# A change to a kernel

A Trainium2 kernel in raw Bass. Each change is traced through the code before it is run; then its result is given, and at the end why.

## The inputs

From the reference program:

~~~python
kernel_name = 'mk_prb_d1_jaxref_r2_8f5806'
_drawn_inputs = setup_inputs
def setup_inputs(seed: int=0):
    np.random.seed(seed)
    _w = jnp.asarray
    def _L0_attn_setup():
        import jax, jax.numpy as jnp
        import numpy as np
        D_MODEL = 512
        N_HEADS = 64
        D_HEAD = D_MODEL // N_HEADS
        B = 2
        S = 1024
        def _xavier(key, fan):
            lim = np.sqrt(6.0 / (2 * fan)).astype(np.float32)
            return jax.random.uniform(key, (fan, fan), dtype=jnp.float32, minval=-lim, maxval=lim)
        key = jax.random.key(seed)
        ks = jax.random.split(key, 9)
        blim = 1.0 / np.sqrt(D_MODEL)
        def bias(k):
            return jax.random.uniform(k, (D_MODEL,), dtype=jnp.float32, minval=-blim, maxval=blim)
        return {'x': jax.random.normal(ks[0], (B, S, D_MODEL), dtype=jnp.float32), 'Wq': _xavier(ks[1], D_MODEL), 'bq': bias(ks[2]), 'Wk': _xavier(ks[3], D_MODEL), 'bk': bias(ks[4]), 'Wv': _xavier(ks[5], D_MODEL), 'bv': bias(ks[6]), 'Wo': _xavier(ks[7], D_MODEL), 'bo': jnp.zeros((D_MODEL,), dtype=jnp.float32), 'beta': jnp.zeros((1,), dtype=jnp.float32)}
    _L0_attn_in = _L0_attn_setup()
    def _L0_ffn_setup():
        import jax, jax.numpy as jnp
        import numpy as np
        FP8_MAX = 448.0
        key = jax.random.key(seed)
        k_x, k_w, k_b = jax.random.split(key, 3)
        B, S, IN, OUT = (4, 4096, 512, 512)
        x = jax.random.normal(k_x, (B, S, IN), dtype=jnp.float32)
        w_fp32 = jax.random.normal(k_w, (OUT, IN), dtype=jnp.float32)
        weight_fp8 = w_fp32.astype(jnp.float8_e4m3fn).astype(jnp.float32)
        bias = jax.random.normal(k_b, (OUT,), dtype=jnp.float32)
        input_scale = jnp.ones((1,), dtype=jnp.float32)
        weight_scale = jnp.ones((1,), dtype=jnp.float32)
        return {'x': x, 'weight_fp8': weight_fp8, 'bias': bias, 'input_scale': input_scale, 'weight_scale': weight_scale}
    _L0_ffn_in = _L0_ffn_setup()
    _d = {'L0_attn_x': _L0_attn_in['x'], 'L0_attn_Wq': _L0_attn_in['Wq'], 'L0_attn_bq': _L0_attn_in['bq'], 'L0_attn_Wk': _L0_attn_in['Wk'], 'L0_attn_bk': _L0_attn_in['bk'], 'L0_attn_Wv': _L0_attn_in['Wv'], 'L0_attn_bv': _L0_attn_in['bv'], 'L0_attn_Wo': _L0_attn_in['Wo'], 'L0_attn_bo': _L0_attn_in['bo'], 'L0_attn_beta': _L0_attn_in['beta'], 'L0_ffn_weight_fp8': _L0_ffn_in['weight_fp8'], 'L0_ffn_bias': _L0_ffn_in['bias'], 'L0_ffn_input_scale': _L0_ffn_in['input_scale'], 'L0_ffn_weight_scale': _L0_ffn_in['weight_scale']}
    _x0 = _d['L0_attn_x']
    _d['L0_attn_x'] = jax.random.normal(jax.random.fold_in(jax.random.key(seed), 1), (4, 2048, 512), dtype=_x0.dtype)
    del _x0
    return _d
def setup_inputs(seed=0):
    import zlib
    import numpy as np
    out = dict(_drawn_inputs(seed))
    spreads = {'L0_attn_bo': (0.0, 0.8)}
    factors = {'L0_attn_Wq': 8.0,
     'L0_attn_bq': 24.819,
     'L0_attn_Wk': 8.0,
     'L0_attn_bk': 27.858,
     'L0_attn_Wv': 8.0,
     'L0_attn_bv': 8.0,
     'L0_attn_Wo': 8.0}
    for name, (base, spread) in spreads.items():
        noise = np.random.default_rng([zlib.crc32(name.encode()), seed]).standard_normal(out[name].shape)
        drawn = base * np.exp(spread * noise) if base else spread * noise
        out[name] = jnp.asarray(drawn.astype(out[name].dtype))
    for name, factor in factors.items():
        out[name] = (out[name] * factor).astype(out[name].dtype)
    return out
~~~

## The kernel

This version passes the check below. Parts that the changes do not touch are left out, as marked.

~~~python
from contextlib import ExitStack
import numpy as np
import concourse.bass as bass
import concourse.mybir as mybir
F32 = mybir.dt.float32
F16 = mybir.dt.float16
I32 = mybir.dt.int32
ALU = mybir.AluOpType
ACT = mybir.ActivationFunctionType
AX = mybir.AxisListType
P = 128
SEQS = 4
TOK = P // SEQS
LEN = 2048
DM = 512
HEADS = 64
DH = DM // HEADS
J = 4
GP = 2
SP = 2
G = HEADS // J
KC = DM // P
# ... lines 23 to 25 left out
SLOTS = 4
VW = DH + 1
GW = SEQS * VW
# ... lines 29 to 37 left out
MATRICES = 5
MQ, MK, MV, MO, MF = range(MATRICES)
C_ID = 0
C_HEAD = C_ID + P
C_SEQ = C_HEAD + J
C_PAIR = C_SEQ + SEQS
C_TRI = C_PAIR + SP
C_ALL = C_TRI + TOK
class Step:
# ... lines 47 to 56 left out
    def parity(self):
        return self.off % 2
    @property
    def slot(self):
        return self.off % SLOTS
    @property
    def half(self):
# ... lines 64 to 67 left out
    def exists(self):
        return not isinstance(self.k, int) or 0 <= self.off < STEPS
    def after(self, n):
        return not isinstance(self.k, int) or self.off >= n
# ... lines 72 to 79 left out
def build(nc, x, wq, bq, wk, bk, wv, bv, wo, bo, beta, wf, bf, in_scale, w_scale, const, out):
    x_t = x.rearrange("b (t s) d -> t b s d", s=TOK)
    out_t = out.rearrange("b (t s) d -> t b s d", s=TOK)
    with ExitStack() as ctx:
        def sb(name, shape, dt=F32):
            return ctx.enter_context(nc.sbuf_tensor(name, shape, dt))
        def ps(name, cols):
            return ctx.enter_context(nc.psum_tensor(name, [P, cols], F32))
        def sem(name):
            return ctx.enter_context(nc.semaphore(name))
        cst = sb("cst", [P, C_ALL])
        ident = cst[:, C_ID:C_ID + P]
        head_mask = cst[:, C_HEAD:C_HEAD + J]
        seq_mask = cst[:, C_SEQ:C_SEQ + SEQS]
        pair_mask = cst[:, C_PAIR:C_PAIR + SP]
        tri = cst[:, C_TRI:C_TRI + TOK]
        w_hi = sb("w_hi", [P, MATRICES, KC, DM], F16)
        w_lo = sb("w_lo", [P, MATRICES, KC, DM], F16)
        w_own = [sb(f"w_own{n}", [P, KC, DM]) for n in range(3)]
# ... lines 99 to 134 left out
        xq = sb("xq", [P, SLOTS, KC, P], F16)
        q_max = sb("q_max", [P, HEADS])
        k_max = sb("k_max", [P, HEADS])
        k_sum = sb("k_sum", [P, HEADS])
        q_shift = sb("q_shift", [P, DM])
        k_shift = sb("k_shift", [P, DM])
        q_e = sb("q_e", [P, DM])
        k_e = sb("k_e", [P, 2, DM])
        vp = sb("vp", [P, 2, HEADS, VW])
        qT = sb("qT", [P, 2, G, TOK])
        kT = sb("kT", [P, G, TOK])
        k_pairs = w_own[1][:, :, :].rearrange("p (n c) (g s) -> p n (c g) s", n=2, s=TOK)\
            .rearrange("p n (g c) s -> p n g c s", c=SP)
# ... lines 148 to 155 stand in the diff
        ah = sb("ah", [P, J, P], F16)
        al = sb("al", [P, J, P], F16)
        o_sb = sb("o_sb", [P, 2, DM])
        w_nat = [None] * MATRICES
        w_nat[MK], w_nat[MQ], w_nat[MV] = (w[:, :, :] for w in w_own)
        w_nat[MF] = att[:, :, :, :, :].rearrange("p b g j s -> p (b g j s)").rearrange("p (c d) -> p c d", c=KC)
        w_nat[MO] = q_heads[:, 1].rearrange("p g j s -> p (g j s)").rearrange("p (c d) -> p c d", c=KC)
        wo_sorted = w_nat[MK]
        bv_sorted = o_sb[:, 0, :]
        q_ps = ps("q_ps", DM)
        k_ps = ps("k_ps", DM)
        vo_ps = ps("vo_ps", DM)
        t_ps = ps("t_ps", DM)
        s_ps = ps("s_ps", 2 * DM)
        a_ps = ps("a_ps", 2 * DM)
# ... lines 171 to 173 left out
        a_rows = a_view.rearrange("p n (l r) -> p n l r", l=GP)
        setup_banks = [b[:, n * DM:(n + 1) * DM] for b, n in
                       ((q_ps, 0), (k_ps, 0), (vo_ps, 0), (s_ps, 0), (s_ps, 1), (a_ps, 0), (a_ps, 1))]
        c_loaded, b_loaded, m_loaded = sem("c_loaded"), sem("b_loaded"), sem("m_loaded")
        w_loaded = [sem(f"w_loaded{n}") for n in range(MATRICES)]
        amax_ready, amax_shared = sem("amax_ready"), sem("amax_shared")
        chain = sem("chain")
        mult_ready, beta_exped, in_inv_ready = sem("mult_ready"), sem("beta_exped"), sem("in_inv_ready")
        wo_ordered, lo_summed, lo_shared = sem("wo_ordered"), sem("lo_summed"), sem("lo_shared")
        wt_done, wh_ready, wl_ready = sem("wt_done"), sem("wh_ready"), sem("wl_ready")
        bias_ready, obias_ready = sem("bias_ready"), sem("obias_ready")
        primed, oseed_ready = sem("primed"), sem("oseed_ready")
        kseed_ready, qseed_ready = sem("kseed_ready"), sem("qseed_ready")
        bvT_done, bvh_ready, bvl_ready = sem("bvT_done"), sem("bvh_ready"), sem("bvl_ready")
        bvo_done, fold_ready = sem("bvo_done"), sem("fold_ready")
        x_loaded = [sem(f"x_loaded{n}") for n in range(SLOTS)]
        r_loaded = [sem("r_loaded0"), sem("r_loaded1")]
        stored = [sem("stored0"), sem("stored1")]
        stats_ready, mv_ready, rstd_ready = sem("stats_ready"), sem("mv_ready"), sem("rstd_ready")
        var_ready, half_ready, guess_ready = sem("var_ready"), sem("half_ready"), sem("guess_ready")
        newton_const = sem("newton_const")
        newton_steps = sem("newton_steps")
        xn_ready, xh_ready, xl_ready = sem("xn_ready"), sem("xh_ready"), sem("xl_ready")
        x_turned, xq_turned = sem("x_turned"), sem("xq_turned")
        y_ready, yexp_ready, magic_ready = sem("y_ready"), sem("yexp_ready"), sem("magic_ready")
        ysum_ready, yround_ready, xq_ready = sem("ysum_ready"), sem("yround_ready"), sem("xq_ready")
        q_done, k_done, v_done = sem("q_done"), sem("k_done"), sem("v_done")
        qmax_ready, qshift_ready, qe_ready = sem("qmax_ready"), sem("qshift_ready"), sem("qe_ready")
# ... lines 202 to 209 stand in the diff
        strun_ready, stseqs_ready = sem("strun_ready"), sem("stseqs_ready")
        a_done, rec_ready, an_ready = sem("a_done"), sem("rec_ready"), sem("an_ready")
        aT_done, ah_ready, al_ready = sem("aT_done"), sem("ah_ready"), sem("al_ready")
        dve_waited, pe_waited = sem("dve_waited"), sem("pe_waited")
        f_done, o_done, o_ready = sem("f_done"), sem("o_done"), sem("o_ready")
        block = ctx.enter_context(nc.Block())
        weights = [wq, wk, wv, wo, wf]
        turn = [MK, MQ, MV, MF, MO]
        chunks = MATRICES * KC
        qkv_chunks = 3 * KC
# ... lines 220 to 233 left out
        def _(sp):
            def load_x(t):
                if t.after(SLOTS):
                    sp.wait_ge(xn_ready, (t - SLOTS + 1).n)
                sp.dma_start(x_in[:, t.slot, :], x_t[t.n]).then_inc(x_loaded[t.slot], 16)
            def move_v(t):
                sp.wait_ge(vp_ready, (t + 1).n)
                if t.after(2):
                    sp.wait_ge(a_done, (t - 1).n)
                for b in range(SEQS):
                    for gp in range(GP):
                        to = SP * gp + b % SP
                        sp.dma_start(v_groups[TOK * to:TOK * (to + 1), t.parity, to, b // SP],
                                     vp[TOK * b:TOK * (b + 1), t.parity, HEADS // GP * gp:HEADS // GP * (gp + 1)])\
                            .then_inc(v_moved[t.parity][b], 16)
            def turn_x(t):
                sp.wait_ge(xl_ready, (t + 1).n)
                if t.after(2):
                    sp.wait_ge(v_done, (t - 1).n)
                sp.dma_start_transpose(xT[:, t.parity].rearrange("p h c s -> p (h c) s"),
                                       x_split[:, :, :].rearrange("p h d -> p (h d)")).then_inc(x_turned, 16)
            def turn_xq(t):
                sp.wait_ge(xq_ready, (t + 1).n)
                if t.after(SLOTS):
                    sp.wait_ge(f_done, (t - SLOTS + 1).n)
                sp.dma_start_transpose(xq[:, t.slot, :, :], xq_rows[:, :]).then_inc(xq_turned, 16)
            def body(i):
# ... lines 261 to 269 left out
                if t.exists():
                    sp.wait_ge(o_ready, (t + 1).n)
                    sp.dma_start(out_t[t.n], o_sb[:, t.parity, :]).then_inc(stored[t.parity], 16)
                if i.exists():
                    sp.dma_start(x_res[:, i.parity, :], x_t[i.n]).then_inc(r_loaded[i.parity], 16)
# ... lines 275 to 286 left out
            sp.wait_ge(v_cleared, 2)
# ... lines 288 to 292 left out
        def _(pool):
            gp = nc.gpsimd
            gp.memset(three_halves[:, :], 1.5).then_inc(newton_const, 1)
            pool.wait_ge(newton_const, 1)
            def root(t):
                pool.wait_ge(guess_ready, (t + PAIR).half)
# ... lines 299 to 301 left out
                for n in range(NEWTON):
                    done = t.half * (4 * NEWTON - 1) + 4 * n
                    sq, half, plus, nxt = (newton[:, n, c, :] for c in range(4))
# ... lines 305 to 308 left out
                    gp.tensor_tensor(sq, r, r, ALU.mult).then_inc(newton_steps, 1)
                    pool.wait_ge(newton_steps, done + 1)
                    gp.tensor_tensor(half, sq, minus_half[:, :], ALU.mult).then_inc(newton_steps, 1)
                    pool.wait_ge(newton_steps, done + 2)
                    gp.tensor_tensor(plus, half, three_halves[:, :], ALU.add).then_inc(newton_steps, 1)
# ... lines 314 to 317 left out
            def low_input(t):
                pool.wait_ge(xh_ready, (t + 1).n)
                if t.after(1):
                    pool.wait_ge(x_turned, t.n * 16)
                gp.tensor_tensor(x_split[:, 1, :], xn[:, :], x_split[:, 0, :], ALU.subtract)\
                    .then_inc(xl_ready, 1)
            def rounding(t):
                pool.wait_ge(y_ready, (t + 1).n)
                pool.wait_ge(magic_ready, (t + 1).n)
                gp.tensor_tensor(y_sum[:, :], y[:, :], y_magic[:, :], ALU.add).then_inc(ysum_ready, 1)
                pool.wait_ge(ysum_ready, (t + 1).n)
                if t.after(1):
# ... lines 330 to 336 stand in the diff
                    root(i + PAIR)
                if (i + 1).exists():
# ... lines 339 to 344 stand in the diff
            pool.wait_ge(amax_ready, 3)
            gp.partition_all_reduce(amax_all[:, 0:MO], amax[:, 0:MO], P, bass.bass_isa.ReduceOp.max)\
                .then_inc(amax_shared, 1)
            pool.wait_ge(amax_ready, MATRICES)
            gp.partition_all_reduce(amax_all[:, MO:], amax[:, MO:], P, bass.bass_isa.ReduceOp.max)\
                .then_inc(amax_shared, 1)
            pool.wait_ge(b_loaded, 16 * 5)
            pool.wait_ge(mult_ready, 1)
            for m in (MK, MQ):
                gp.tensor_tensor(bias[:, m, :], bias[:, m, :],
                                 w_scale_up[:, m:m + 1].to_broadcast([P, DM]), ALU.mult)\
# ... lines 356 to 360 left out
            gp.tensor_tensor(bias[:, 3, :], bias[:, 3, :], bias[:, 4, :], ALU.add).then_inc(obias_ready, 1)
# ... lines 362 to 366 left out
        def _(act):
            sc = nc.scalar
            act.wait_ge(m_loaded, 48)
            sc.activation(exp_beta[:, :], scal[:, 0:1], ACT.Exp).then_inc(beta_exped, 1)
            act.wait_ge(in_inv_ready, 1)
            def high_input(t):
                act.wait_ge(xn_ready, (t + 1).n)
                if t.after(1):
                    act.wait_ge(x_turned, t.n * 16)
                sc.activation(x_split[:, 0, :], xn[:, :], ACT.Copy).then_inc(xh_ready, 1)
# ... lines 377 to 379 left out
                sc.activation(y[:, :], xn[:, :], ACT.Copy, scale=in_inv[:, :]).then_inc(y_ready, 1)
            def body(i, last_weights=None, fold=False):
                t = i - 2
                if t.exists():
                    if (t + 1).exists():
                        act.wait_ge(vp_ready, (t + 2).n)
                    else:
                        act.wait_ge(o_ready, t.n)
                    if t.off == 0 and isinstance(t.k, int):
                        act.wait_ge(fold_ready, 1)
                    sc.activation(vo_ps[:, :], bias[:, 3, :], ACT.Copy, scale=out_up[:, :])\
                        .then_inc(oseed_ready, 1)
                if (i + 1).exists():
                    high_input(i + 1)
                if i.exists():
                    act.wait_ge(kshift_ready, (i + 1).n)
                    if i.after(2):
                        act.wait_ge(state_done, (i - 1).n)
# ... lines 398 to 400 left out
                    if (i + 1).exists():
                        sc.activation(k_ps[:, :], bias[:, MK, :], ACT.Copy).then_inc(kseed_ready, 1)
                t = i - 2
                if t.exists():
                    act.wait_ge(aT_done, (t + 1).n)
                    if t.after(1):
                        act.wait_ge(o_done, t.n)
                    sc.activation(flat(ah[:, :, :]), t_ps[:, :], ACT.Copy).then_inc(ah_ready, 1)
                if fold:
                    act.wait_ge(bvT_done, 1)
                    sc.activation(flat(ah[:, :, :]), t_ps[:, :], ACT.Copy).then_inc(bvh_ready, 1)
                if last_weights:
                    last_weights()
                if i.exists():
# ... lines 415 to 417 left out
                    for c in range(SP):
                        last = sc.activation(k_pairs[:, i.parity, :, c, :], kT[:, :, :], ACT.Copy,
                                             scale=pair_mask[:, c:c + 1])
                    last.then_inc(kpairs_ready, 1)
                    act.wait_ge(qshift_ready, (i + 1).n)
                    if i.after(1):
                        act.wait_ge(qT_ready, i.n)
                    sc.activation(q_e[:, :], q_shift[:, :], ACT.Exp, scale=q_exp_scale[:, :])\
                        .then_inc(qe_ready, 1)
                    if (i + 1).exists():
                        sc.activation(q_ps[:, :], bias[:, MQ, :], ACT.Copy).then_inc(qseed_ready, 1)
                    act.wait_ge(qT_ready, (i + 1).n)
                    if i.after(2):
                        act.wait_ge(scores_done, (i - 1).n * 2)
                    for j in range(J):
                        last = sc.activation(q_heads[:, i.parity, :, j, :], qT[:, i.parity, :, :],
                                             ACT.Copy, scale=head_mask[:, j:j + 1])
                    last.then_inc(qheads_ready, 1)
# ... lines 436 to 447 stand in the diff
                    n = turn.index(m) * KC + c
                    act.wait_ge(wt_done, n + 1)
                    sc.activation(w_hi[:, m, c, :], bank_of(n), ACT.Copy,
                                  scale=w_mult[:, m:m + 1]).then_inc(wh_ready, 1)
            def late_weights():
                act.wait_ge(w_loaded[MO], 16)
                for oc in range(KC):
                    last = sc.activation(wo_sorted[:, oc, :].rearrange("p (u h r) -> p u h r", u=J, h=2),
                                         w_nat[MO][:, oc, :].rearrange("p (h u r) -> p u h r", u=J, h=2),
                                         ACT.Copy)
                last.then_inc(wo_ordered, 1)
# ... lines 459 to 461 left out
                act.wait_ge(wl_ready, chunks - KC)
# ... lines 463 to 465 left out
            act.wait_ge(w_loaded[MV], 16)
# ... lines 467 to 475 left out
            sc.activation(k_ps[:, :], bias[:, MK, :], ACT.Copy).then_inc(kseed_ready, 1)
            sc.activation(q_ps[:, :], bias[:, MQ, :], ACT.Copy).then_inc(qseed_ready, 1)
            body(Step(0, 0), last_weights=late_weights)
            body(Step(0, 1), fold=True)
            iterations(act, body, first=2)
        @block.vector
        def _(dve):
            links = [0]
            def link(instruction):
                instruction.then_inc(chain, 1)
# ... lines 486 to 492 stand in the diff
                v.bn_stats(stats[:, :], x_in[:, t.slot, :]).then_inc(stats_ready, 1)
                dve.wait_ge(stats_ready, (t + 1).n)
                dve.sem_inc(dve_waited, 1)
                v.bn_aggr(mv[:, t.slot, :], stats[:, :]).then_inc(mv_ready, 1)
                dve.wait_ge(mv_ready, (t + 1).n)
            def variances(t):
                pair = slice(t.slot, t.slot + PAIR)
                if t.after(PAIR):
                    dve.wait_ge(rstd_ready, t.half)
                v.tensor_scalar(var_e[:, :], mv[:, pair, 1], EPS, None, ALU.add).then_inc(var_ready, 1)
                v.tensor_scalar(minus_half[:, :], mv[:, pair, 1], EPS, -0.5, ALU.add, ALU.mult)
                dve.wait_ge(var_ready, (t + PAIR).half)
                v.tensor_scalar(shifted[:, :], var_e[:, :].bitcast(I32), 1, None,
                                ALU.logical_shift_right).then_inc(half_ready, 1)
                dve.wait_ge(half_ready, (t + PAIR).half)
                v.tensor_scalar(guess[:, :].bitcast(I32), shifted[:, :], -1, RSQRT_GUESS,
                                ALU.mult, ALU.add).then_inc(guess_ready, 1)
            def normalise(t):
                dve.wait_ge(rstd_ready, (t + PAIR).half)
# ... lines 512 to 514 left out
                v.tensor_scalar(xn[:, :], x_in[:, t.slot, :], mv[:, t.slot, 0:1],
                                rstd[:, t.slot:t.slot + 1], ALU.subtract, ALU.mult).then_inc(xn_ready, 1)
            def magic(t):
# ... lines 518 to 523 left out
                v.tensor_scalar(y_magic[:, :], y_exp[:, :], FP8_MIN_NORMAL, ROUND_TO_4_BITS,
                                ALU.max, ALU.mult).then_inc(magic_ready, 1)
            def quantise(t):
                dve.wait_ge(yround_ready, (t + 1).n)
                if t.after(1):
                    dve.wait_ge(xq_turned, t.n * 16)
                v.tensor_scalar(xq_rows[:, :], y_round[:, :], FP8_MAX, -FP8_MAX, ALU.min, ALU.max)\
                    .then_inc(xq_ready, 1)
            def shift(i, bank, done, mx, mx_ready, sh, sh_ready, exped):
                dve.wait_ge(done, (i + 1).n)
                v.tensor_reduce(mx[:, :], heads(bank[:, :]), AX.X, ALU.max).then_inc(mx_ready, 1)
                dve.wait_ge(mx_ready, (i + 1).n)
                if i.after(1):
                    dve.wait_ge(exped, i.n)
                v.tensor_tensor(heads(sh[:, :]), heads(bank[:, :]), per_head(mx[:, :]), ALU.subtract)\
# ... lines 539 to 548 stand in the diff
            def add_state(t):
# ... lines 550 to 557 stand in the diff
                                .rearrange("p g j s -> p (g j) s"),
                                s_ps[:, DM * (c % 2):DM * (c % 2 + 1)].rearrange("p (h s) -> p h s", s=TOK),
                                tri[:, None, :].to_broadcast([P, 4 * J, TOK]), ALU.mult)\
                    .then_inc(att_ready, 1)
            def normalise_attention(t):
                dve.wait_ge(a_done, (t + 1).n)
                for n in range(2):
                    a_n_ps = a_view[:, n, :].rearrange("p (m w) -> p m w", w=VW)
                    last = v.reciprocal(den_rec[:, n, :], a_n_ps[:, :, DH])
                last.then_inc(rec_ready, 1)
                dve.wait_ge(rec_ready, (t + 1).n)
                if t.after(1):
                    dve.wait_ge(aT_done, t.n)
                for n in range(2):
                    a_n_ps = a_view[:, n, :].rearrange("p (g b w) -> p g b w", b=SEQS, w=VW)
                    rec = den_rec[:, n, :].rearrange("p (g b) -> p g b", b=SEQS)
                    last = v.tensor_tensor(
                        a_n[:, :, n * G // 2:(n + 1) * G // 2, :].rearrange("p b g d -> p g b d"),
                        a_n_ps[:, :, :, 0:DH],
                        rec[:, :, :, None].to_broadcast([P, G // 2, SEQS, DH]), ALU.mult)
                last.then_inc(an_ready, 1)
            def key_sums(i):
# ... lines 580 to 583 left out
                if i.after(2):
                    dve.wait_ge(state_done, (i - 1).n)
                    for b in range(SEQS):
                        dve.wait_ge(v_moved[i.parity][b], i.half * 16 * GP)
# ... lines 588 to 590 left out
                if i.after(1):
                    dve.wait_ge(kpairs_ready, i.n)
                v.transpose(kT[:, :, :].rearrange("p g s -> p (g s)"), k_e[:, i.parity, :])\
                    .then_inc(kT_ready, 1)
            def output(t):
                dve.wait_ge(o_done, (t + 1).n)
                dve.wait_ge(r_loaded[t.parity], (t + 2).half * 16)
                if t.after(2):
                    dve.wait_ge(stored[t.parity], t.half * 16)
                v.scalar_tensor_tensor(o_sb[:, t.parity, :], vo_ps[:, :], out_dn[:, :],
                                       x_res[:, t.parity, :], ALU.mult, ALU.add).then_inc(o_ready, 1)
            def scale_values(i):
                dve.wait_ge(v_done, (i + 1).n)
                dve.wait_ge(krec_ready, (i + 1).n)
                v.tensor_tensor(vp[:, i.parity, :, 0:DH], heads(vo_ps[:, :]),
                                vp[:, i.parity, :, DH:VW].to_broadcast([P, HEADS, DH]), ALU.mult)\
# ... lines 607 to 612 stand in the diff
                    if i.after(1):
                        quantise(i)
                    shift(i, k_ps, k_done, k_max, kmax_ready, k_shift, kshift_ready, ke_ready)
# ... lines 616 to 621 stand in the diff
                        .then_inc(al_ready, 1)
                if fold:
                    dve.wait_ge(bvh_ready, 1)
                    v.tensor_tensor(flat(al[:, :, :]), t_ps[:, :], flat(ah[:, :, :]), ALU.subtract)\
                        .then_inc(bvl_ready, 1)
                if last_weights:
                    last_weights()
                if i.exists():
                    key_sums(i)
                    shift(i, q_ps, q_done, q_max, qmax_ready, q_shift, qshift_ready, qe_ready)
                if t.exists():
                    mask_scores(t, 2)
                    mask_scores(t, 3)
                if i.exists():
                    dve.wait_ge(qe_ready, (i + 1).n)
                    if i.after(2):
# ... lines 638 to 645 stand in the diff
                                           ALU.mult, ALU.add).then_inc(fold_ready, 1)
                if (i + 3).exists():
                    statistics(i + 3)
                if i.parity == 0 and (i + PAIR).exists():
                    variances(i + PAIR)
                if (i - 2).exists():
                    output(i - 2)
                if t.exists() and i.exists():
# ... lines 654 to 661 stand in the diff
                dve.wait_ge(w_loaded[m], 16)
                v.tensor_reduce(amax[:, m:m + 1], w_nat[m][:, :, :], AX.XY, ALU.max,
                                apply_absolute_value=True).then_inc(amax_ready, 1)
            def powers(part):
                link(v.tensor_scalar(amax_all[:, part], amax_all[:, part], 1e-18, 1e18, ALU.max, ALU.min))
                link(v.tensor_scalar(w_top[:, part].bitcast(I32), amax_all[:, part].bitcast(I32), EXPONENT,
                                     None, ALU.bitwise_and))
                link(v.tensor_scalar(w_scale_dn[:, part], w_top[:, part], 2.0, None, ALU.mult))
                link(v.reciprocal(w_scale_up[:, part], w_scale_dn[:, part]))
            def low_parts(m):
                for c in range(KC):
# ... lines 673 to 712 left out
            v.tensor_tensor(w_mult[:, MF:], both_scales[:, :], out_up[:, :], ALU.mult).then_inc(mult_ready, 1)
# ... lines 714 to 724 left out
        def _(pe):
            mm = nc.tensor.matmul
            transpose = nc.tensor.transpose
            def v_head(g):
                return J * (G // GP * (g % GP) + g // GP)
            def project(bank, t, m, seeded):
                for c in range(KC):
                    mm(bank[:, :], xT[:, t.parity, 0, c, :], w_hi[:, m, c, :], start=(c == 0 and not seeded),
                       stop=False, skip_group_check=seeded)
                    mm(bank[:, :], xT[:, t.parity, 0, c, :], w_lo[:, m, c, :], start=False, stop=False,
                       skip_group_check=seeded)
                    last = mm(bank[:, :], xT[:, t.parity, 1, c, :], w_hi[:, m, c, :], start=False,
                              stop=(c == KC - 1), skip_group_check=seeded)
                return last
            def project_out(rest):
                for j in range(J):
                    mm(vo_ps[:, :], ah[:, j, :], w_hi[:, MO, j, :], start=(j == 0 and not rest), stop=False,
                       skip_group_check=rest)
                    mm(vo_ps[:, :], ah[:, j, :], w_lo[:, MO, j, :], start=False, stop=False,
                       skip_group_check=rest)
                    last = mm(vo_ps[:, :], al[:, j, :], w_hi[:, MO, j, :], start=False, stop=(j == J - 1),
# ... lines 746 to 751 stand in the diff
                        g = GP * (4 * half + q) + gp
                        for n in range(SEQS // SP):
                            rows = slice(SP * TOK * n, SP * TOK * (n + 1))
                            last = mm(s_ps[SP * TOK * gp:SP * TOK * (gp + 1), DM * n + P * q:DM * n + P * (q + 1)],
                                      k_pairs[rows, t.parity, g, :, :].rearrange("p c s -> p (c s)"),
                                      q_heads[rows, t.parity, g, :, :], start=True, stop=True)
# ... lines 758 to 798 stand in the diff
                        last = transpose(t_ps[:, P * j:P * (j + 1)],
                                         bv_sorted[:, P * j:P * (j + 1)],
# ... lines 801 to 874 stand in the diff
                else:
                    pe.wait_ge(w_loaded[m], 16)
                for c in range(KC):
                    n = turn.index(m) * KC + c
                    if last_in_bank(n) is not None:
                        pe.wait_ge(wl_ready, last_in_bank(n) + 1)
                    for oc in range(KC):
                        src = (wo_sorted if m == MO else w_nat[m])[:, oc, c * P:(c + 1) * P]
                        dst = bank_of(n)[:, oc * P:(oc + 1) * P]
                        if m == MV:
                            dst = bank_of(n).rearrange("p (g q u f) -> p q u g f", g=GP, q=KC, f=J * DH)[:, oc]
                        last = transpose(dst, src, ident)
                    last.then_inc(wt_done, 1)
# ... lines 888 to 895 left out
            mm(q_ps[:, :], w_hi[:, MK, 0, 0:P], w_hi[:, MK, 0, :], start=True, stop=True).then_inc(primed, 1)
# ... lines 897 to 928 left out
~~~

## The check

Each version is built for the chip and then run in the instruction-level simulator with its race detector on. The run must end, and the outputs must be finite and agree with the reference within bounds. A version can fail by a data race, a semaphore race, a deadlock, NaN or inf, wrong values, a read of memory that it has not written, or a refusal by the build. The simulator fills memory that was never written with NaN and refuses most reads of bytes that still belong to an earlier tile. The race detector takes semaphore waits and drains, with what follows from them, as order. Queue order serves between TensorE's matmuls and transposes, except in the row-tile case below; on another engine it does not order a compute instruction's write after an earlier compute instruction's read, whatever the distance. It also counts as data races, when nothing orders them, two engines on one PSUM bank and 32-partition quadrant, reads included; two matmuls from different row tiles of one tiling mode into one bank and quadrant; and two Pool instructions in which different Q7 cores both read or both write the same 16 partitions, the cores being counted from each operand's start partition. A wait on an engine's compute instruction covers its earlier compute instructions. Most reads of SBUF or PSUM bytes last written under another tensor's name are refused, padding included.

## Change 1, to the kernel above

~~~diff
--- before.py
+++ after.py
@@ -148,8 +148,10 @@
         q_heads = sb("q_heads", [P, 2, G, J, TOK])
         v_groups = sb("v_groups", [P, 2, GP * SP, SEQS // SP, G // GP, J, VW])
         att = sb("att", [P, SEQS // SP, G // GP, J, TOK])
-        st_masked = sb("st_masked", [P, G, J, VW])
-        st_run = sb("st_run", [P, G, J, VW])
+        v_pairs = w_own[0][:, :, :].rearrange("p c d -> p (c d)")[:, 0:SP * HEADS * VW]\
+            .rearrange("p (c h w) -> p c h w", c=SP, h=HEADS)
+        st_masked = sb("st_masked", [P, SEQS // SP, G // J, SP, J, VW])
+        st_run = sb("st_run", [P, SEQS // SP, G // J, SP, J, VW])
         st_seqs = sb("st_seqs", [P, 2, G, J, SEQS, VW])
         den_rec = sb("den_rec", [P, 2, G // 2 * SEQS])
         a_n = sb("a_n", [P, SEQS, G, DH])
@@ -202,8 +204,8 @@
         kmax_ready, kshift_ready, ke_ready = sem("kmax_ready"), sem("kshift_ready"), sem("ke_ready")
         ksum_ready, krec_ready, vp_ready = sem("ksum_ready"), sem("krec_ready"), sem("vp_ready")
         qT_ready, kT_ready = sem("qT_ready"), sem("kT_ready")
-        qheads_ready, v_cleared = sem("qheads_ready"), sem("v_cleared")
-        kpairs_ready = sem("kpairs_ready")
+        qheads_ready, v_cleared, st_cleared = sem("qheads_ready"), sem("v_cleared"), sem("st_cleared")
+        kpairs_ready, vpairs_ready = sem("kpairs_ready"), sem("vpairs_ready")
         v_moved = [[sem(f"v_moved{n}_{b}") for b in range(SEQS)] for n in range(2)]
         scores_done, att_ready = sem("scores_done"), sem("att_ready")
         state_done, masked_ready = sem("state_done"), sem("masked_ready")
@@ -330,7 +332,18 @@
                     pool.wait_ge(xq_ready, t.n)
                 gp.tensor_tensor(y_round[:, :], y_sum[:, :], y_magic[:, :], ALU.subtract)\
                     .then_inc(yround_ready, 1)
+            def pair_values(t):
+                pool.wait_ge(vp_ready, (t + 1).n)
+                if t.after(1):
+                    pool.wait_ge(state_done, t.n)
+                for c in range(SP):
+                    last = gp.tensor_tensor(v_pairs[:, c].rearrange("p h w -> p (h w)"),
+                                            vp[:, t.parity].rearrange("p h w -> p (h w)"),
+                                            pair_mask[:, c:c + 1].to_broadcast([P, HEADS * VW]), ALU.mult)
+                last.then_inc(vpairs_ready, 1)
             def body(i):
+                if (i - 1).exists() and i.exists():
+                    pair_values(i - 1)
                 if (i + 1).exists():
                     low_input(i + 1)
                 if i.parity == 0 and (i + PAIR).exists():
@@ -339,6 +352,7 @@
                     rounding(i + 1)
             for n in range(2):
                 gp.memset(v_groups[:, n], 0.0).then_inc(v_cleared, 1)
+            gp.memset(st_seqs[:, 1].rearrange("p g j b w -> p (g j b w)"), 0.0).then_inc(st_cleared, 1)
             root(Step(0, 0))
             low_input(Step(0, 0))
             rounding(Step(0, 0))
@@ -436,12 +450,15 @@
                 t = i - 1
                 if t.exists() and i.exists():
                     act.wait_ge(strun_ready, (t + 1).n)
+                    if not t.after(1):
+                        act.wait_ge(st_cleared, 1)
                     if t.after(1):
                         act.wait_ge(a_done, t.n)
                     for b in range(SEQS):
-                        last = sc.activation(st_seqs[:, i.parity, :, :, b, :].rearrange("p g j w -> p (g j) w"),
-                                             st_run[:, :, :, :].rearrange("p g j w -> p (g j) w"),
-                                             ACT.Copy, scale=seq_mask[:, b:b + 1])
+                        for u in range(J):
+                            last = sc.activation(st_seqs[TOK * b:TOK * (b + 1), i.parity, u::J, :, b, :],
+                                                 st_run[TOK * u:TOK * (u + 1), b // SP, :, b % SP, :, :],
+                                                 ACT.Copy)
                     last.then_inc(stseqs_ready, 1)
             def high_parts(m):
                 for c in range(KC):
@@ -486,7 +503,7 @@
                 links[0] += 1
                 dve.wait_ge(chain, links[0])
             v = nc.vector
-            link(v.memset(st_run[:, :, :, :], 0.0))
+            link(v.memset(st_run[:, :, :, :, :, :], 0.0))
             link(v.memset(st_seqs[:, 0].rearrange("p g j b w -> p (g j b w)"), 0.0))
             def statistics(t):
                 dve.wait_ge(x_loaded[t.slot], (t + SLOTS).quarter * 16)
@@ -539,10 +556,9 @@
                     .then_inc(sh_ready, 1)
             def mask_state(t):
                 dve.wait_ge(state_done, (t + 1).n)
-                for n in range(2):
-                    half = slice(n * G // 2, (n + 1) * G // 2)
+                for n in range(SEQS // SP):
                     last = v.tensor_tensor(
-                        st_masked[:, half, :, :],
+                        st_masked[:, n].rearrange("p q c j w -> p (q c) j w"),
                         a_state[:, n, :].rearrange("p (g j w) -> p g j w", j=J, w=VW),
                         head_mask[:, None, :, None].to_broadcast([P, G // 2, J, VW]), ALU.mult)
                 last.then_inc(masked_ready, 1)
@@ -550,8 +566,8 @@
                 dve.wait_ge(masked_ready, (t + 1).n)
                 if t.after(1):
                     dve.wait_ge(stseqs_ready, t.n)
-                v.tensor_tensor(st_run[:, :, :, :], st_run[:, :, :, :], st_masked[:, :, :, :], ALU.add)\
-                    .then_inc(strun_ready, 1)
+                v.tensor_tensor(st_run[:, :, :, :, :, :], st_run[:, :, :, :, :, :], st_masked[:, :, :, :, :, :],
+                                ALU.add).then_inc(strun_ready, 1)
             def mask_scores(t, c):
                 dve.wait_ge(scores_done, t.n * 2 + c // 2 + 1)
                 v.tensor_tensor(att[:, c % 2, 4 * (c // 2):4 * (c // 2) + 4, :, :]
@@ -607,6 +623,8 @@
                     .then_inc(vp_ready, 1)
             def body(i, last_weights=None, fold=False):
                 t = i - 1
+                if (i - 2).exists():
+                    normalise_attention(i - 2)
                 if (i + 1).exists():
                     normalise(i + 1)
                 if i.exists():
@@ -616,6 +634,8 @@
                 if t.exists():
                     mask_scores(t, 0)
                     mask_scores(t, 1)
+                    if i.exists():
+                        mask_state(t)
                 if (i - 2).exists():
                     dve.wait_ge(ah_ready, (i - 1).n)
                     v.tensor_tensor(flat(al[:, :, :]), t_ps[:, :], flat(ah[:, :, :]), ALU.subtract)\
@@ -638,8 +658,6 @@
                         dve.wait_ge(qheads_ready, (i - 1).n)
                         dve.wait_ge(a_done, (i - 1).n)
                     v.transpose(qT[:, i.parity].rearrange("p g s -> p (g s)"), q_e[:, :]).then_inc(qT_ready, 1)
-                if t.exists() and i.exists():
-                    mask_state(t)
                 if fold:
                     dve.wait_ge(bvo_done, 1)
                     v.scalar_tensor_tensor(bias[:, 3, :], vo_ps[:, :], out_dn[:, :], bias[:, 3, :],
@@ -654,8 +672,6 @@
                     add_state(t)
                 if (i + 1).exists():
                     magic(i + 1)
-                if t.exists():
-                    normalise_attention(t)
                 if i.exists():
                     scale_values(i)
             def largest(m):
@@ -746,6 +762,13 @@
                               skip_group_check=rest)
                 return last
             def scores(t, half):
+                if half == 0:
+                    pe.wait_ge(kpairs_ready, (t + 1).n)
+                    pe.wait_ge(qheads_ready, (t + 1).n)
+                    if t.after(1):
+                        pe.wait_ge(att_ready, t.n * 4)
+                else:
+                    pe.wait_ge(att_ready, t.n * 4 + 2)
                 pe.sem_inc(pe_waited, 1)
                 for q in range(4):
                     for gp in range(GP):
@@ -758,41 +781,99 @@
                 last.then_inc(scores_done, 1)
             def state(t):
                 pe.wait_ge(ke_ready, (t + 1).n)
-                pe.wait_ge(vp_ready, (t + 1).n)
+                pe.wait_ge(vpairs_ready, (t + 1).n)
                 if t.after(1):
                     pe.wait_ge(an_ready, t.n)
                 pe.sem_inc(pe_waited, 1)
-                for g in range(G):
-                    n = g // (G // 2)
-                    col = DM * n + J * VW * (g % (G // 2))
+                for c4 in range(G // J):
+                    for u in range(J):
+                        g = J * c4 + u
+                        for n in range(SEQS // SP):
+                            rows = slice(SP * TOK * n, SP * TOK * (n + 1))
+                            col = DM * n + SP * J * VW * c4
+                            last = mm(a_ps[TOK * u:TOK * (u + 1), col:col + SP * J * VW],
+                                      k_e[rows, t.parity, TOK * g:TOK * (g + 1)],
+                                      v_pairs[rows, :, v_head(g):v_head(g) + J, :]
+                                      .rearrange("p c j w -> p c (j w)"), start=True, stop=True)
+                last.then_inc(state_done, 1)
+            def keys(i):
+                pe.wait_ge(x_turned, (i + 1).n * 16)
+                pe.wait_ge(kseed_ready, (i + 1).n)
+                project(k_ps, i, MK, seeded=True).then_inc(k_done, 1)
+            def queries(i):
+                pe.wait_ge(qseed_ready, (i + 1).n)
+                project(q_ps, i, MQ, seeded=True).then_inc(q_done, 1)
+            def values(i, fold):
+                if fold:
+                    pe.wait_ge(fold_ready, 1)
+                if (i - 2).exists():
+                    pe.wait_ge(o_ready, (i - 1).n)
+                project(vo_ps, i, MV, seeded=False).then_inc(v_done, 1)
+            def turn_attention(t):
+                pe.wait_ge(an_ready, (t + 1).n)
+                if t.after(1):
+                    pe.wait_ge(al_ready, t.n)
+                else:
+                    pe.wait_ge(bvl_ready, 1)
+                for b in range(SEQS):
+                    last = transpose(t_ps[:, :].rearrange("p (j b s) -> p b j s", b=SEQS, s=TOK)[:, b],
+                                     a_n[:, b, :, :].rearrange("p g d -> p (g d)"), ident)
+                last.then_inc(aT_done, 1)
+            def quantised(t, low_part):
+                pe.wait_ge(xq_turned, (t + 1).n * 16)
+                pe.wait_ge(oseed_ready, (t + 1).n)
+                for c in range(KC):
+                    last = mm(vo_ps[:, :], xq[:, t.slot, c, :], w_hi[:, MF, c, :], start=False,
+                              stop=False, skip_group_check=True)
+                    if low_part:
+                        last = mm(vo_ps[:, :], xq[:, t.slot, c, :], w_lo[:, MF, c, :], start=False,
+                                  stop=False, skip_group_check=True)
+                last.then_inc(f_done, 1)
+            def output_product(t):
+                pe.wait_ge(ah_ready, (t + 1).n)
+                pe.wait_ge(al_ready, (t + 1).n)
+                project_out(rest=True).then_inc(o_done, 1)
+            def inter(t, more):
+                pe.wait_ge(qT_ready, (t + 1).n)
+                if more:
+                    pe.wait_ge(masked_ready, (t + 1).n)
+                else:
+                    pe.wait_ge(an_ready, t.n)
+                if t.after(1):
+                    pe.wait_ge(stseqs_ready, t.n)
+                for n in range(2):
+                    for gp in range(GP):
+                        for u in range(J):
+                            g = G // 2 * n + GP * u + gp
+                            mm(a_rows[TOK * u:TOK * (u + 1), n, gp, :], qT[:, t.parity, g, :],
+                               st_seqs[:, t.parity, g].rearrange("p j b w -> p (j b w)"),
+                               start=(gp == 0), stop=False, skip_group_check=True)
+            def intra(t, h):
+                pe.wait_ge(att_ready, t.n * 4 + 2 * h + 2)
+                if h == 0:
                     for b in range(SEQS):
-                        rows = slice(TOK * b, TOK * (b + 1))
-                        last = mm(a_ps[rows, col:col + J * VW], k_e[rows, t.parity, TOK * g:TOK * (g + 1)],
-                                  vp[rows, t.parity, v_head(g):v_head(g) + J, :], start=True, stop=True)
-                last.then_inc(state_done, 1)
+                        pe.wait_ge(v_moved[t.parity][b], (t + 2).half * 16 * GP)
+                    pe.sem_inc(pe_waited, 1)
+                for n in range(SEQS // SP):
+                    for j in range(J):
+                        cols = slice(GW * j + SP * VW * n, GW * j + SP * VW * (n + 1))
+                        for u in range(J):
+                            last = mm(a_rows[TOK * u:TOK * (u + 1), h, :, cols],
+                                      att[:, n, J * h + u, j, :],
+                                      v_groups[:, t.parity, :, n, J * h + u, j, :], start=False, stop=True,
+                                      skip_group_check=True)
+                if h == 1:
+                    last.then_inc(a_done, 1)
             def body(i, low_part=True, last_weights=None, fold=False):
-                if i.exists():
-                    pe.wait_ge(x_turned, (i + 1).n * 16)
-                    pe.wait_ge(kseed_ready, (i + 1).n)
-                    project(k_ps, i, MK, seeded=True).then_inc(k_done, 1)
-                t = i - 1
+                t, d = i - 1, i - 2
+                if i.exists():
+                    keys(i)
                 if t.exists():
-                    pe.wait_ge(kpairs_ready, (t + 1).n)
-                    pe.wait_ge(qheads_ready, (t + 1).n)
-                    if t.after(1):
-                        pe.wait_ge(att_ready, t.n * 4)
                     scores(t, 0)
-                t = i - 2
-                if t.exists():
-                    pe.wait_ge(an_ready, (t + 1).n)
-                    if t.after(1):
-                        pe.wait_ge(al_ready, t.n)
-                    else:
-                        pe.wait_ge(bvl_ready, 1)
-                    for b in range(SEQS):
-                        last = transpose(t_ps[:, :].rearrange("p (j b s) -> p b j s", b=SEQS, s=TOK)[:, b],
-                                         a_n[:, b, :, :].rearrange("p g d -> p (g d)"), ident)
-                    last.then_inc(aT_done, 1)
+                    if i.exists():
+                        state(t)
+                if d.exists():
+                    turn_attention(d)
                 if fold:
                     pe.wait_ge(bias_ready, 3)
                     for j in range(J):
@@ -801,74 +882,27 @@
                                          ident)
                     last.then_inc(bvT_done, 1)
                 if i.exists():
-                    pe.wait_ge(qseed_ready, (i + 1).n)
-                    project(q_ps, i, MQ, seeded=True).then_inc(q_done, 1)
+                    queries(i)
                 if last_weights:
                     last_weights()
-                t = i - 1
                 if t.exists():
-                    pe.wait_ge(att_ready, t.n * 4 + 2)
                     scores(t, 1)
-                    if i.exists():
-                        state(t)
                 if fold:
                     pe.wait_ge(vp_ready, 1)
                     pe.wait_ge(wl_ready, chunks)
                     pe.wait_ge(bvh_ready, 1)
                     pe.wait_ge(bvl_ready, 1)
                     project_out(rest=False).then_inc(bvo_done, 1)
-                t = i - 2
+                if d.exists():
+                    quantised(d, low_part)
+                    output_product(d)
                 if t.exists():
-                    pe.wait_ge(xq_turned, (t + 1).n * 16)
-                    pe.wait_ge(oseed_ready, (t + 1).n)
-                    for c in range(KC):
-                        last = mm(vo_ps[:, :], xq[:, t.slot, c, :], w_hi[:, MF, c, :], start=False,
-                                  stop=False, skip_group_check=True)
-                        if low_part:
-                            last = mm(vo_ps[:, :], xq[:, t.slot, c, :], w_lo[:, MF, c, :], start=False,
-                                      stop=False, skip_group_check=True)
-                    last.then_inc(f_done, 1)
-                t = i - 2
+                    inter(t, i.exists())
+                if i.exists():
+                    values(i, fold)
                 if t.exists():
-                    pe.wait_ge(ah_ready, (t + 1).n)
-                    pe.wait_ge(al_ready, (t + 1).n)
-                    project_out(rest=True).then_inc(o_done, 1)
-                t = i - 1
-                if t.exists():
-                    pe.wait_ge(qT_ready, (t + 1).n)
-                    if i.exists():
-                        pe.wait_ge(masked_ready, (t + 1).n)
-                    else:
-                        pe.wait_ge(an_ready, t.n)
-                    if t.after(1):
-                        pe.wait_ge(stseqs_ready, t.n)
-                    for n in range(2):
-                        for gp in range(GP):
-                            for u in range(J):
-                                g = G // 2 * n + GP * u + gp
-                                mm(a_rows[TOK * u:TOK * (u + 1), n, gp, :], qT[:, t.parity, g, :],
-                                   st_seqs[:, t.parity, g].rearrange("p j b w -> p (j b w)"),
-                                   start=(gp == 0), stop=False, skip_group_check=True)
-                    pe.wait_ge(att_ready, (t + 1).n * 4)
-                    for b in range(SEQS):
-                        pe.wait_ge(v_moved[t.parity][b], (t + 2).half * 16 * GP)
-                    pe.sem_inc(pe_waited, 1)
-                    for h in range(2):
-                        for n in range(SEQS // SP):
-                            for j in range(J):
-                                cols = slice(GW * j + SP * VW * n, GW * j + SP * VW * (n + 1))
-                                for u in range(J):
-                                    last = mm(a_rows[TOK * u:TOK * (u + 1), h, :, cols],
-                                              att[:, n, J * h + u, j, :],
-                                              v_groups[:, t.parity, :, n, J * h + u, j, :], start=False, stop=True,
-                                              skip_group_check=True)
-                    last.then_inc(a_done, 1)
-                if i.exists():
-                    if fold:
-                        pe.wait_ge(fold_ready, 1)
-                    if (i - 2).exists():
-                        pe.wait_ge(o_ready, (i - 1).n)
-                    project(vo_ps, i, MV, seeded=False).then_inc(v_done, 1)
+                    intra(t, 0)
+                    intra(t, 1)
             def transpose_weights(m):
                 if m == MO:
                     pe.wait_ge(wo_ordered, 1)
~~~

### Trace

1. Hunks in order.
- `v_pairs`: new fp32 view of the first 1152 of 2048 elements in `w_own[0]`. `st_masked` and `st_run` are reshaped to [P,2,4,2,4,9], still 576 elements. SBUF does not grow.
- Semaphores `st_cleared` and `vpairs_ready` are added.
- Pool: `pair_values(i-1)` at the top of `body(i)`, and a memset of `st_seqs[:, 1]`.
- ACT: the masked `st_seqs` copy becomes 16 block copies from quadrant u to quadrant b.
- DVE: `mask_state` takes new shapes and moves after `mask_scores(t, 1)`; `normalise_attention` moves to the top of the next body.
- PE: `state` contracts 64 rows against `v_pairs`, and the body is split into helpers. `state` now precedes `turn_attention`; `values` now precedes `intra`.

2. Arithmetic of `state`. For g = 4*c4+u the output is `a_ps[32u:32u+32, 512n+72*c4 : +72]`. At c4=3 the columns end at 288, inside the bank. lhsT is [64,32]; rhs is [64,2,36], 72 columns. Writing 2-D output from 3-D rhs occurs in `scores` too, so counts decide. Are two row tiles in one bank and quadrant? Rows 0-63 go only to bank n=0 and rows 64-127 only to bank n=1, because `col = DM * n + ...`. None shared. Each product has `start=True` on its own columns and nothing accumulates, so clearing the bits of earlier columns loses no data, as the Trainium skill's PSUM page says: only bits are cleared.

3. Meaning of the result. From its use with `k_pairs` (blocks of kT per sequence b, 64-row products), `pair_mask[p, c]` selects (p//32)%2 == c; its constant is not printed. Partition 32u+(j',f) at column (c4, c, j, w) then holds sequence b = 2n+c of group 4*c4+u. `mask_state` reads 8 blocks of 36 per n as "(q c)", matching 72*c4+36*c. `head_mask` depends on the row within the quadrant, as its use against every quadrant shows. ACT copies `st_run[32u.., b//SP, :, b%SP]`, shape [32,4,4,9], to `st_seqs[32b.., u::J, :, b, :]`, shape [32,4,4,9], with g = u+4*c4. The indices agree.

4. Are the off-diagonal blocks of `st_seqs` defined? The old copies wrote all partitions; the new ones write only quadrant b for column b. Parity 0 is zeroed by the linked DVE memset, parity 1 by Pool. The first ACT write, i=1 and t=0, goes to parity 1 after `act.wait_ge(st_cleared, 1)`. At i=2 parity 0 is written after `strun_ready`, which lies behind the DVE memset. `inter` at t=1 waits `stseqs_ready` 1, which carries the Pool memset with it. No NaN path remains.

5. `v_pairs` against earlier use of `w_own[0]`, which is also `wo_sorted`. `late_weights` writes it on ACT during `body(0)`; PE's MO transposes read it after `wo_ordered`. `pair_values(0)` waits `vp_ready` 1, posted by `scale_values(0)` after `v_done` 1. In PE's `body`, `last_weights()` precedes `values(0)`, and a wait covers earlier instructions of that engine. DVE's `largest(MK)` is earlier on the queue that posts `vp_ready`. The tensor name is the same, so no foreign-name read. Lines 99-134 are left out, so another alias there cannot be checked.

6. Reuse of `v_pairs` and `vp`. At t=1 Pool waits `state_done` 1, so the readers in state(0) are finished; at t=9 it waits 9. `state(t)` waits `vpairs_ready` t+1, and the increment on the c=1 product covers c=0. May DVE overwrite `vp[parity]` during the Pool read? `key_sums(i)` waits `state_done` i-1, hence state(i-2), hence `vpairs_ready` i-1. Ordered. Both Pool instructions start at partition 0, so every Q7 core keeps its own partitions, and no operand is in PSUM.

7. DVE reuse of `st_masked`: `add_state(t-1)` reads it in `body(i-1)`, `mask_state(t)` now writes it earlier in `body(i)`. Queue order does not count. The chain is add_state(t-1), then later on DVE `scale_values(t)` posting `vp_ready` t+1, Pool, `vpairs_ready`, PE `state(t)`, and `dve.wait_ge(state_done, (t + 1).n)`. That wait comes before the write and covers the read. `st_run` against ACT readers keeps `stseqs_ready` t.

8. Moved `normalise_attention(i-2)`: waits `a_done` i-1. Can PE touch `a_ps` meanwhile? The next write is `state(i-1)`, which waits `an_ready` i-1; at the end, i=STEPS, there is no state and `inter` waits `an_ready` t.n = STEPS-1. `den_rec` from i-3 was read before `an_ready` i-2, which state(i-2) waited for before the intra that posts `a_done` i-1; at the last call, `inter`'s `an_ready` wait does the same. The final call is i=STEPS+1, t=STEPS-1, the trip that also outputs it.

9. Bank state at t=0: `a_ps` serves weight setup too. DVE's `last_weights` precedes `scale_values(0)`, so `vp_ready` 1, and through it `vpairs_ready` 1, covers those PSUM reads; ACT's reads precede DVE's work through `wh_ready`, though `low_parts`' wait is left out.

10. Lost waits. `v_done` no longer follows `intra(t)`, and `vp_ready` no longer follows `a_done`. Who leaned on that? `move_v`, the `st_seqs` copy and the qT write each name `a_done` themselves. Writes to `att` are covered by `scores_done` 2t+1, since intra(t-1) is earlier on TensorE. `turn_x` needs only the projections, and `values` is still their last.

11. Deadlock around `mask_state(t)` in `body(i)`, taking i=5. It needs state(4): `vpairs_ready` 5 from the top of Pool `body(5)`, needing `vp_ready` 5 and `state_done` 4, both from bodies 4; `an_ready` 4 from the top of DVE `body(5)`, needing `a_done` 4 from PE `body(4)`; `ke_ready` 5, ACT body 4. Before it on PE, `keys` needs x_turned 6 and kseed 6, both from bodies 4, and `scores(4, 0)` needs kpairs 5, qheads 5, att_ready 16. Pool's body 4 ends at rounding(5), needing `magic(5)` of DVE body 4. ACT's `aT_done` 4 follows state on PE, and DVE's `ah_ready` wait comes after mask_state. No edge points back.
- Later, `scores(t, 1)` needs att_ready 4t+2, posted before mask_state; `intra` halves need 4t+2 and 4t+4. All are ahead on DVE.

12. Legality: ACT moves 32 partitions between quadrant starts, with one input and three free dims. The five free dims of `st_run` are contiguous and fold into one run for memset and add. The matmul tile is 64 rows by 32 columns with starts 0/64 and 32u, allowed starts on the TensorE page.

13. Weighing: no fault was found. The riskiest new access is Pool's write of `v_pairs` over `wo_sorted`, closed by `pool.wait_ge(vp_ready, (t + 1).n)`; next is the early `mask_state` write, closed by the `state_done` wait. Doubt remains in left-out aliases and builder limits. The forecast is a pass.

Verdict before the run: it passes the check (chance of passing: 84 in 100).

### Result

The version passed the check.

## Why change 1 passed

A near version was refused by the build:

~~~text
AssertionError: ran out of SBUF while allocating tensor o_sb (dt.float32[128, 2, 512]); need 4096B, have 2752B (base=226592, top=229344)
  line 959, in kernel: build(nc, *args, out)
  line 159, in build: o_sb = sb("o_sb", [P, 2, DM])
  line 85, in sb: return ctx.enter_context(nc.sbuf_tensor(name, shape, dt))
~~~

From that version to this one:

~~~diff
--- before.py
+++ after.py
@@ -149,5 +149,6 @@
         v_groups = sb("v_groups", [P, 2, GP * SP, SEQS // SP, G // GP, J, VW])
         att = sb("att", [P, SEQS // SP, G // GP, J, TOK])
-        v_pairs = sb("v_pairs", [P, SP, HEADS, VW])
+        v_pairs = w_own[0][:, :, :].rearrange("p c d -> p (c d)")[:, 0:SP * HEADS * VW]\
+            .rearrange("p (c h w) -> p c h w", c=SP, h=HEADS)
         st_masked = sb("st_masked", [P, SEQS // SP, G // J, SP, J, VW])
         st_run = sb("st_run", [P, SEQS // SP, G // J, SP, J, VW])
~~~

The weakest place is where the 4608 bytes per partition of `v_pairs` go: SP * HEADS * VW = 2 * 64 * 9 = 1152 fp32 elements.

The near version allocated them with `sb("v_pairs", [P, SP, HEADS, VW])`, and the build stopped at `o_sb`: "need 4096B, have 2752B", which is 1344 short. The view of `w_own[0]`, whose partition row holds 8192 bytes, takes no new space. By the message's figures, 2752 + 4608 = 7360 bytes would then be free at `o_sb`, leaving 3264 after it. The deciding rule, that every allocation must fit below the top, comes from the message.

The view is sound only if the weights in those bytes are dead. `w_own[0]` is `w_nat[MK]` and later `wo_sorted`. Pool's first write waits `pool.wait_ge(vp_ready, (t + 1).n)`, and `vp_ready` follows `v_done`. In PE's `body`, `last_weights()` stands before `values(i, fold)`, so that wait covers the MO transposes if the unprinted PE call passes them to trip 0.

In later trips `pool.wait_ge(state_done, t.n)` keeps Pool from overwriting values that `state` still reads. The passing run agrees with this order.

On a chip. No chip run of this version is shown, and a pass in the simulator leaves that open.

The trace in hindsight. Step 5 decided it, with step 1's "SBUF does not grow": the alias is what makes the kernel fit, and `vp_ready` is what makes the alias safe. The trace did not work out that a separate tensor would not fit.

Steps 5 and 9 rested on left-out lines, the calls that hand `last_weights` to PE's and DVE's `body`, and step 9 also on the wait in `low_parts`. Step 3 inferred the constant of `pair_mask` from its use. For this simulator run, the pass settles the doubts over another alias of `w_own[0]`, those waits, the mask's values and builder limits.

To carry over. When a change adds a scratch buffer to a nearly full SBUF as a view of a weight tensor, add up its bytes per partition, then find the last reader of the old contents and the wait that orders the first new write after it.
